# A change to a kernel

A Trainium2 kernel in raw Bass. Each change is traced through the code before it is run; then its result is given, and at the end why.

## The inputs

From the reference program:

~~~python
kernel_name = 'mk_early_fusion_d1_tok_img1024_r4_e3d413'
~~~

The reference program's inputs, by name, type and shape:

~~~text
x: float32 [32, 3, 96, 96]
txt: float32 [32, 32, 256]
L0_tok_g1: float32 [768]
L0_tok_b1: float32 [768]
L0_tok_W_mlp: float32 [768, 256]
L0_tok_b_mlp: float32 [256]
L0_tok_g2: float32 [256]
L0_tok_b2: float32 [256]
L0_attn_Wqkv: float32 [768, 256]
L0_attn_bqkv: float32 [768]
L0_attn_Wproj: float32 [256, 256]
L0_attn_bproj: float32 [256]
L0_ffn_w_gate: float32 [768, 256]
L0_ffn_w_up: float32 [768, 256]
L0_ffn_w_down: float32 [256, 768]
~~~

## The kernel

This version passes the check below. Parts that the changes do not touch are left out, as marked.

~~~python
from contextlib import ExitStack
import concourse.bass as bass
from concourse import mybir
P = 128
B, CH, IMG = 32, 3, 96
PS = 16
GRID = IMG // PS
N_IMG, N_TXT = GRID * GRID, 32
T = N_IMG + N_TXT
TOK = B * T
NT = TOK // P
D = 256
DC = D // P
PD = PS * PS * CH
KC = PD // P
HEADS, HD = 16, 16
# ... lines 17 to 19 left out
HALF_B = B // 2
TP = HALF_B * GRID
BG = 4
NBG = B // BG
GT = BG * T
# ... lines 25 to 30 stand in the diff
MRING = 4
MAGIC = 12582912.0
MAGIC16 = MAGIC / 65536.0
NEG = -1e30
LN_EPS, TOK_EPS = 1e-5, -1e-5
f32, bf16, f16 = mybir.dt.float32, mybir.dt.bfloat16, mybir.dt.float16
ALU, ACT, AX = mybir.AluOpType, mybir.ActivationFunctionType, mybir.AxisListType
class Chain:
    def __init__(self, eng, sem):
        self.eng, self.sem, self.n, self.more = eng, sem, 0, 0
    def __call__(self, ins):
        self.n += 1
        ins.then_inc(self.sem, 1)
# ... lines 44 to 49 left out
def program(nc, x, txt, g1, b1, W_mlp, b_mlp, g2, b2, Wqkv, bqkv, Wproj, bproj, w_gate, w_up, w_down,
            scratch, out):
    ctx = ExitStack()
    with ctx:
        def sb(name, shape, dt=f32):
            return ctx.enter_context(nc.sbuf_tensor(name, shape, dt))
        sems = {}
        def sem(name):
            if name not in sems:
                sems[name] = ctx.enter_context(nc.semaphore(name))
            return sems[name]
# ... lines 61 to 67 stand in the diff
        pick = sb("pick", [KROWS, T], bf16)
        zero = sb("zero", [T, 1])
        negm = sb("negm", [T, 2, PAIRS])
# ... lines 71 to 79 stand in the diff
        rs = sb("rs", [P, 5, NT])
        mxs = sb("mxs", [P, 64])
        g1c = sb("g1c", [P, KC])
        b1c = sb("b1c", [P, KC])
        wsc = sb("wsc", [P, 3, 2, 48])
        arena = sb("arena", [P, 39936])
        def at(byte, cols, dt=f32, rows=P):
            size = {f32: 4, bf16: 2, f16: 2}[dt]
            assert byte % 4 == 0 and byte + cols * size <= 39936 * 4
            v = arena[0:rows, byte // 4:(byte + cols * size) // 4]
            return v if dt == f32 else v.bitcast(dt)
# ... lines 91 to 94 left out
        w_tokg = at(84480, KC * D).rearrange("p (k d) -> p k d", k=KC)
        b1_e = at(90624, KC * TP).rearrange("p (k t) -> p k t", k=KC)
        y = [at(92928 + 6144 * t, GRID * D, rows=TP).rearrange("p (w d) -> p w d", w=GRID) for t in (0, 1)]
        g2_b, b2_b, bmlp_b, bias_b = (at(105216 + 1024 * k, D, rows=TP) for k in range(4))
# ... lines 99 to 124 stand in the diff
        upT = at(95232, DC * HID).rearrange("p (c o) -> p c o", c=DC)
        downT = at(101376, MC * D).rearrange("p (c o) -> p c o", c=MC)
        gate = at(0, MC * TOK).rearrange("p (m n) -> p m n", m=MC)
        sig = [at(52224 + 6528 * s, MC * GT).rearrange("p (m n) -> p m n", m=MC) for s in (0, 1)]
        up = at(107520, MC * TOK).rearrange("p (m n) -> p m n", m=MC)
        ps = ctx.enter_context(nc.psum_tensor("ps", [P, 8, 512], f32))
        def ps16(bank):
            return ps[:, bank, :].bitcast(bf16)
# ... lines 133 to 136 left out
        assert len(names) <= 64
        C = {n: sc[:, k:k + 1] for k, n in enumerate(names)}
        tok_groups = [(t, w) for t in (0, 1) for w in range(GRID)]
        LN1 = [(0, 8), (8, 17)]
# ... lines 141 to 156 stand in the diff
            V.tensor_copy(x8T[:, :, P * a:P * b],
                          ps16(n % 2)[:, 0:2 * P * (b - a)].rearrange("p (c n) -> p c n", c=DC)).then_inc(
# ... lines 159 to 161 left out
        def _(sp):
# ... lines 163 to 194 left out
            def fill(hp):
                s, m, row = hp % 2, hp // 4, 32 * (hp % 4)
                for c in range(4):
                    sp.dma_start(ks[s][32 * c:32 * c + 32, :], qk[1][c % 2][row:row + 32, m, :]).then_inc(
                        sem(f"qk_filled{s}"), 16)
                    for j in (0, 1):
                        sp.dma_start(qb[s][32 * c + 16 * j:32 * c + 16 * j + 16, j, :],
                                     qk[0][c // 2][row + 16 * j:row + 16 * j + 16, m, :]).then_inc(
                            sem(f"qk_filled{s}"), 16)
            sp.wait_ge(sem("qb_zeroed"), 2)
            sp.wait_ge(sem("qk_low"), 4)
            sp.wait_ge(sem("qk_high"), 4)
            fill(0)
# ... lines 208 to 222 stand in the diff
                    sem("stored"), 16)
            sp.wait_ge(sem("stored"), 16 * NT)
        @block.gpsimd
        def _(pool):
            chain = Chain(pool, sem("pool_chain"))
            def spread(v, rows):
                return v.rearrange("(a n) -> a n", a=1).broadcast_to([rows, v.shape[0]])
            for dst, src in ((g1c[:, :], g1), (b1c[:, :], b1)):
                v = src.rearrange("(a p c) -> c p a", a=2, c=CH)
                for c in range(CH):
                    pool.dma_start(dst[:, 2 * c:2 * c + 2], v[c], allow_slow_non_contiguous=True).then_inc(sem("param_in"), 16)
            for dst, src, rows in ((bmlp_b, b_mlp, TP), (g2_b, g2, TP), (b2_b, b2, TP), (bproj_b[:, :], bproj, P)):
                pool.dma_start(dst, spread(src, rows)).then_inc(sem("param_in"), 16)
            pool.dma_start(scratch[:, N_IMG:T, :], txt).then_inc(sem("txt_stored"), 16)
# ... lines 237 to 260 stand in the diff
            chain(pool.memset(mask_k[:, :, :], 0.0))
            chain(pool.affine_select(out=mask_k[0:T, :, :], in_=mask_k[0:T, :, :], compare_op=ALU.is_ge,
                                     fill=NEG, base=0, pattern=[[0, MRING * PAIRS], [1, T]],
                                     channel_multiplier=-1))
            chain(pool.memset(pick[:, :], 0.0))
            chain(pool.affine_select(out=pick[:, :], in_=pick[:, :], compare_op=ALU.not_equal, fill=1.0,
                                     base=0, pattern=[[-1, T]], channel_multiplier=1))
# ... lines 268 to 277 stand in the diff
                    sem("w_allmax"), 1)
                pool.wait_ge(sem("w_scale"), n + 1)
                chain(pool.tensor_scalar(raw, raw, C["i" + key], MAGIC, ALU.mult, ALU.add))
                if n == 0:
# ... lines 282 to 292 stand in the diff
                pool.wait_ge(sem("blk_scale"), k + 1)
                chain(pool.tensor_tensor(t, w, wsc[:, k, 1, :].unsqueeze(2).broadcast_to([P, 48, 32]), ALU.mult))
                chain(pool.tensor_scalar(wtmp, wtmp, 1.0, MAGIC, ALU.mult, ALU.add))
                chain(pool.tensor_scalar(wtmp, wtmp, 1.0, -MAGIC, ALU.mult, ALU.add))
                pool.tensor_tensor(w, t, wsc[:, k, 0, :].unsqueeze(2).broadcast_to([P, 48, 32]), ALU.mult).then_inc(
                    sem("ffn_w"), 1)
                pool.wait_ge(sem("ffn_w"), k + 1)
            def all_max(key, ready, n):
                pool.wait_ge(sem(ready), n)
                pool.partition_all_reduce(C[key], C[key], P, bass.bass_isa.ReduceOp.absmax).then_inc(
                    sem(f"{key}_all"), 1)
# ... lines 304 to 311 stand in the diff
                m, half = n // 2, n % 2
                which, tile = m % 2, m // 2
# ... lines 314 to 330 stand in the diff
                if not (isinstance(i, int) and i == 0 and k < 2):
                    pool.wait_ge(sem("mt_done"), UNITS * i + k - 1)
                n0, r, p = negm[:, s, :], negm_r[:, s, :], negm_p[:, s, :]
                zeros = zero[:, :].broadcast_to([T, PAIRS])
                chain(pool.tensor_tensor(p[:, 0:8], n0, zeros, ALU.add))
                chain(pool.tensor_tensor(r[:, 0:8], n0, p[:, 0:8], ALU.subtract))
# ... lines 337 to 363 stand in the diff
                pool.wait_ge(sem("gate_y"), n + 1)
                g = gate[:, :, GT * n:GT * (n + 1)]
                pool.tensor_scalar(g, g, 1.0, -MAGIC, ALU.mult, ALU.add).then_inc(sem("gate_int"), 1)
            all_max("am6", "h_max", 1)
            all_max("amu", "u_max", 1)
            pool.wait_ge(sem("rh"), 1)
            for n in range(NBG):
                g = gate[:, :, GT * n:GT * (n + 1)]
                pool.tensor_scalar(g, g, C["rh"], MAGIC, ALU.mult, ALU.add).then_inc(sem("hid_y"), 1)
            all_max("am7", "p_max", 1)
        @block.scalar
        def _(act):
# ... lines 376 to 388 left out
            for g in range(12):
# ... lines 390 to 398 left out
                b0 = 2 * (g % 2)
                act.activation(xT[g % 2].rearrange("p (a k) t -> p a (k t)", a=2),
                               ps[:, b0:b0 + 2, 0:3 * TP], ACT.Copy).then_inc(sem("xT"), 1)
# ... lines 402 to 404 left out
            act.wait_ge(sem("w_T"), 1)
            act.activation(wqkvT[:, 0, :], ps16(0)[:, 0:3 * D], ACT.Copy).then_inc(sem("wqkvT"), 1)
# ... lines 407 to 413 stand in the diff
                act.wait_ge(sem("rstd"), 5 + n)
                for t in range(a, b):
                    act.activation(x1[:, t, :], h[:, t, :], ACT.Identity, bias=rs[:, 4, t:t + 1],
                                   scale=rs[:, 3, t:t + 1]).then_inc(sem("x1"), 1)
            act.wait_ge(sem("ix"), 1)
            for a, b in QUADS:
                act.activation(x1[:, a:b, :], x1[:, a:b, :], ACT.Identity, bias=C["magic"],
                               scale=C["ix"]).then_inc(sem("x1_y"), 1)
            act.wait_ge(sem("qk_scale"), 1)
            for n in range(8):
# ... lines 424 to 428 left out
                    act.wait_ge(sem("qk_high"), n - 1)
                act.activation(qk32[n % 2].rearrange("p (a n) -> p a n", a=4),
# ... lines 431 to 441 stand in the diff
                if not (isinstance(i, int) and i == 0 and k < 2):
                    act.wait_ge(sem("pv_done"), UNITS * i + k - 1)
# ... lines 444 to 461 stand in the diff
                    out_o(0, k - 1)
            with act.Fori(1, TURNS) as i:
# ... lines 464 to 481 stand in the diff
                for t in range(a, b):
                    act.activation(x2[:, t, :], h[:, t, :], ACT.Identity, bias=rs[:, 4, t:t + 1],
                                   scale=rs[:, 3, t:t + 1]).then_inc(sem("x2"), 1)
            act.wait_ge(sem("ix2"), 1)
            for n, (a, b) in enumerate(TWOS):
                act.activation(x2[:, a:b, :], x2[:, a:b, :], ACT.Identity, bias=C["magic"],
# ... lines 488 to 494 stand in the diff
                g = gate[:, :, bass.ds(GT * n, GT)]
                act.activation(g, g, ACT.Identity, bias=C["magic"], scale=C["rg"]).then_inc(sem("gate_y"), 1)
            def sigmoid(n):
# ... lines 498 to 500 left out
                act.activation(sig[n % 2], gate[:, :, GT * n:GT * (n + 1)], ACT.Sigmoid,
                               scale=C["sg"]).then_inc(sem("sigm"), 1)
# ... lines 503 to 519 left out
                act.activation(g, g, ACT.Identity, bias=C["nmagic"]).then_inc(sem("hid_int"), 1)
                act.activation(u, u, ACT.Identity, bias=C["magic"], scale=C["ru"]).then_inc(sem("up_y"), 1)
# ... lines 522 to 524 left out
                act.activation(u, u, ACT.Identity, bias=C["nmagic"]).then_inc(sem("prod_int"), 1)
        @block.vector
        def _(dve):
# ... lines 528 to 556 left out
            V.tensor_tensor(w_tokg, w_tok, g1c[:, :].unsqueeze(2).broadcast_to([P, KC, D]), ALU.mult).then_inc(
# ... lines 558 to 560 left out
            chain(V.tensor_tensor(bias_b, ps[0:TP, 6, 0:D], bmlp_b, ALU.add))
            for n, (name, raw, key) in enumerate((("wqkv_in", qkv_raw, "qkv"), ("wproj_in", proj_raw, "proj"))):
# ... lines 563 to 569 stand in the diff
                dve.wait_ge(sem("w_allmax"), n + 1)
                scale(f"am{n}", "s" + key, "i" + key, 127.0, 1e-8).then_inc(sem("w_scale"), 1)
            for k in range(3):
# ... lines 573 to 577 left out
                V.reciprocal(inv, s).then_inc(sem("blk_scale"), 1)
# ... lines 579 to 613 left out
            V.tensor_reduce(C["am2"], mxs[:, 0:2], axis=AX.X, op=ALU.max).then_inc(sem("x1_max"), 1)
            dve.wait_ge(sem("am2_all"), 1)
            scale("am2", "sx", "ix", 127.0, 1e-8).then_inc(sem("ix"), 1)
            dve.wait_ge(sem("ix"), 1)
            chain(V.tensor_tensor(C["t0"], C["sx"], C["sqkv"], ALU.mult))
# ... lines 619 to 624 left out
            chain(V.reciprocal(C["if2"], C["t2"]))
            chain(V.tensor_tensor(C["sk"], C["t0"], C["f"], ALU.mult))
# ... lines 627 to 635 stand in the diff
                if n:
                    x8_out(dve, V, n - 1)
            x8_out(dve, V, len(QUADS) - 1)
# ... lines 639 to 648 left out
            def row_max(i, k):
# ... lines 650 to 653 left out
                V.tensor_reduce(negm[:, k % 2, :].rearrange("p (a r) -> p a r", a=2),
                                ps[0:T, b0:b0 + 2, 0:GT].rearrange("p a (r k) -> p a r k", k=T),
                                axis=AX.X, op=ALU.max, negate=True).then_inc(sem("negm"), 1)
            def place(i, k):
                dve.wait_ge(sem("mt_done"), UNITS * i + k + 1)
                if not (isinstance(i, int) and i == 0 and k < MRING):
                    dve.wait_ge(sem("st_done"), UNITS * i + k + 1 - MRING)
                r = ring(k)
                V.tensor_tensor(
# ... lines 663 to 712 stand in the diff
            V.tensor_reduce(C["am4"], mxs[:, 0:len(LN2)], axis=AX.X, op=ALU.max).then_inc(sem("x2_max"), 1)
            dve.wait_ge(sem("am4_all"), 1)
            scale("am4", "sx2", "ix2", 32767.0, 1e-12).then_inc(sem("ix2"), 1)
            for n, (a, b) in enumerate(TWOS):
                dve.wait_ge(sem("x2_T"), n + 1)
                V.tensor_scalar(x2T[:, :, P * a:P * b],
                                ps[:, n % 4, 0:2 * P * (b - a)].rearrange("p (c n) -> p c n", c=DC),
                                -MAGIC, None, ALU.add).then_inc(sem("x2T"), 1)
            def part_max(which, src, n, m):
                dve.wait_ge(sem(f"{which}_out"), 3 * n + m + 1)
                dve.wait_ge(sem("x2_max"), 1)
                V.tensor_reduce(mxs[:, bass.ds(3 * n + m, 1)], src[:, 2 * m:2 * m + 2, bass.ds(GT * n, GT)],
                                axis=AX.XY, op=ALU.max, apply_absolute_value=True).then_inc(
# ... lines 726 to 733 left out
                chain(V.tensor_scalar(C["t0"], C[mx], unit_scale, 1.0 / 32767.0, ALU.mult, ALU.mult))
                chain(V.tensor_scalar(C[s], C["t0"], 1e-12, None, ALU.max))
# ... lines 736 to 787 left out
        def _(pe):
            mm, tr = nc.tensor.matmul, nc.tensor.transpose
            pe.wait_ge(sem("ident"), 1)
# ... lines 791 to 806 left out
            for g in range(12):
# ... lines 808 to 812 left out
                for k in range(KC):
                    ins = mm(ps[0:TP, 4 + g % 2, 0:D], xT[g % 2][:, k, :], w_tokg[:, k, :], start=k == 0,
                             stop=k == KC - 1)
                ins.then_inc(sem("tok_mm"), 1)
            pe.wait_ge(sem("w_int"), 1)
            for c in range(DC):
# ... lines 819 to 829 stand in the diff
                pe.wait_ge(sem("x8"), n + 1)
                if n >= 2:
                    pe.wait_ge(sem("x8T"), n - 1)
                for t in range(a, b):
                    for c in range(DC):
                        ins = tr(ps16(n % 2)[:, P * (b - a) * c + P * (t - a):P * (b - a) * c + P * (t - a + 1)],
                                 x8[:, t, P * c:P * (c + 1)], ident16[:, :])
                ins.then_inc(sem("x8_T"), 1)
            pe.wait_ge(sem("x8T"), len(QUADS))
            pe.wait_ge(sem("wprojT"), 1)
# ... lines 840 to 856 left out
                    pe.wait_ge(sem("vals"), n - 7)
# ... lines 858 to 861 left out
                ins.then_inc(sem("v_mm"), 1)
            pe.wait_ge(sem("vals"), B // 2)
            pe.wait_ge(sem("masks"), 1)
# ... lines 865 to 880 left out
                    pe.wait_ge(sem("rows"), UNITS * i + k)
                tr(ps16(7)[MROW:KROWS, 0:T], negm_p[:, k % 2, :], ident16[0:T, 0:T]).then_inc(
                    sem("mt_done"), 1)
            def scores_T(i, k):
                s, j0 = k // 8, GT * (k % 8)
                pe.wait_ge(sem("rows"), UNITS * i + k + 1)
                if not (isinstance(i, int) and i == 0 and k < 1):
                    pe.wait_ge(sem("probs"), UNITS * i + k)
                for a in (0, 1):
                    mm(ps[0:T, 4 + a, 0:GT], pick[:, :], mask_k[:, ring(k), GT * a:GT * (a + 1)], start=True,
                       stop=False)
                    for b in (0, 1):
                        c0 = j0 + T * (2 * a + b)
                        ins = mm(ps[0:T, 4 + a, 2 * T * b:2 * T * (b + 1)].rearrange("p (j q) -> p j q", j=2),
# ... lines 895 to 911 stand in the diff
                    if lag <= k and k - lag < until:
                        f(i, k - lag)
                    elif k < lag and not isinstance(i, int):
# ... lines 915 to 922 left out
            pe.wait_ge(sem("probs"), UNITS * TURNS)
            pe.wait_ge(sem("o_out"), UNITS * TURNS)
            pe.wait_ge(sem("rows"), UNITS * TURNS)
            jobs = [(k, c, r) for k in (0, 1) for c in range(DC) for r in range(6)] + \
                   [(2, c, r) for c in range(MC) for r in range(DC)]
            for n in range(9):
                if n % 3 == 0:
                    pe.wait_ge(sem("ffn_w"), n // 3 + 1)
                if n >= 3:
                    pe.wait_ge(sem("ffnwT"), n - 2)
                for q in range(4):
                    k, c, r = jobs[4 * n + q]
# ... lines 935 to 949 stand in the diff
                if n >= 4:
                    pe.wait_ge(sem("x2T"), n - 3)
                for c in range(DC):
                    for t in range(a, b):
                        o = P * ((b - a) * c + t - a)
                        ins = tr(ps[:, n % 4, o:o + P], x2[:, t, P * c:P * (c + 1)], ident[:, :])
                ins.then_inc(sem("x2_T"), 1)
            pe.wait_ge(sem("x2T"), len(TWOS))
            pe.wait_ge(sem("ffnwT"), 9)
# ... lines 959 to 1002 left out
~~~

## The check

Each version is built for the chip and then run in the instruction-level simulator with its race detector on. The run must end, and the outputs must be finite and agree with the reference within bounds. A version can fail by a data race, a semaphore race, a deadlock, NaN or inf, wrong values, a read of memory that it has not written, or a refusal by the build. The simulator fills memory that was never written with NaN and refuses most reads of bytes that still belong to an earlier tile.

## Change 1, to the kernel above

~~~diff
--- before.py
+++ after.py
@@ -25,6 +25,8 @@
 PAIRS = 2 * BG
 UNITS = 16
 TURNS = HEADS // 4
+PIECES = 4
+VC = HD + 1
 MROW = 96
 MPARTS = 3
 KROWS = MROW + MPARTS * PAIRS
@@ -61,7 +63,7 @@
         h = sb("h", [P, NT, D])
         ffn_w = sb("ffn_w", [P, 3, 1536])
         wqkvT = sb("wqkvT", [P, DC, 3 * D], bf16)
-        wprojT = sb("wprojT", [P, TURNS, D], bf16)
+        wprojT = sb("wprojT", [P, DC, D], bf16)
         ident = sb("ident", [P, P])
         ident16 = sb("ident16", [P, P], bf16)
         bproj_b = sb("bproj_b", [P, D])
@@ -71,9 +73,6 @@
         negm_r = sb("negm_r", [T, 2, PAIRS])
         negm_p = sb("negm_p", [T, 2, MPARTS * PAIRS], bf16)
         qk_bias = sb("qk_bias", [P, 4])
-        v_bias = sb("v_bias", [P, TURNS])
-        v_sel = sb("v_sel", [P, 4])
-        v_rows = sb("v_rows", [P, 1])
         sc = sb("sc", [P, 64])
         st = sb("st", [P, NT * 6])
         mv = sb("mv", [P, NT, 2])
@@ -99,26 +98,27 @@
         qkv_raw = at(109312, 1536)
         proj_raw = at(115456, 512)
         qkv_int = at(117504, 1536, bf16).rearrange("p (r f) -> p r f", r=6)
-        proj_int = at(120576, 1024, bf16).rearrange("p (r h e) -> p r h e", r=2, e=32)
+        proj_int = at(120576, 512, bf16).rearrange("p (r f) -> p r f", r=2)
         x1 = at(0, NT * D).rearrange("p (t d) -> p t d", t=NT)
         x8 = at(18432, NT * D, bf16).rearrange("p (t d) -> p t d", t=NT)
         x8T = at(27136, DC * TOK, bf16).rearrange("p (c n) -> p c n", c=DC)
         qk32 = [at(4352 * k, 1088) for k in (0, 1)]
         qk = [[at(36864 + 8704 * (2 * a + b), 2 * TOK, f16).rearrange("p (m n) -> p m n", m=2)
                for b in (0, 1)] for a in (0, 1)]
-        vals = at(71680, B * D, rows=T).rearrange("p (b f) -> p b f", b=B)
-        qb = [at(104448 + 8704 * s, 2 * TOK, f16).rearrange("p (j n) -> p j n", j=2) for s in (0, 1)]
-        ks = [at(121856 + 4352 * s, TOK, f16) for s in (0, 1)]
-        pt = [at(130560 + 2176 * s, PAIRS * T, rows=T) for s in (0, 1)]
-        vst = at(149760, 512, rows=T).rearrange("p (s n) -> p s n", s=2)
+        vals = at(71680, B * HEADS * VC, rows=T).rearrange("p (b h e) -> p b h e", b=B, h=HEADS)
+        qb = [at(106496 + 8704 * s, 2 * TOK, f16).rearrange("p (j n) -> p j n", j=2) for s in (0, 1)]
+        ks = [at(123904 + 4352 * s, TOK, f16) for s in (0, 1)]
+        pt = [at(132608 + 2176 * s, PAIRS * T, rows=T) for s in (0, 1)]
+        rec = [at(136960 + 128 * s, 32, rows=T).rearrange("p (b j) -> p b j", j=2) for s in (0, 1)]
+        vbias_b = at(137472, D, rows=T)
         mask_q = at(151808, GT, bf16, rows=T)
         mask_k = at(152352, MRING * PAIRS * T, bf16, rows=KROWS).rearrange(
             "p (r n) -> p r n", r=MRING)
         own = at(156704, PAIRS * T, bf16)
-        ot = at(0, TURNS * TOK)
-        sums = at(134912, TOK)
+        ot = at(0, TURNS * B * 4 * VC, rows=T).rearrange("p (i b f) -> p i b f", i=TURNS, b=B)
         wtmp = at(143616, 1536)
-        o8 = at(36864, TURNS * TOK, bf16).rearrange("p (i n) -> p i n", i=TURNS)
+        oy = at(107520, B * D, rows=T).rearrange("p (c b f) -> p c b f", c=DC, b=B)
+        o8T = at(36864, DC * TOK, bf16).rearrange("p (c n) -> p c n", c=DC)
         x2 = at(54272, NT * D).rearrange("p (t d) -> p t d", t=NT)
         x2T = at(71680, DC * TOK).rearrange("p (c n) -> p c n", c=DC)
         gateT = at(89088, DC * HID).rearrange("p (c o) -> p c o", c=DC)
@@ -141,16 +141,26 @@
         LN2 = [(0, 5), (5, 9), (9, 13), (13, 17)]
         QUADS = [(0, 4), (4, 8), (8, 12), (12, 16), (16, 17)]
         TWOS = [(t, min(t + 2, NT)) for t in range(0, NT, 2)]
+        INV_AT = [(4 * p + 9) % UNITS for p in range(PIECES)]
+        SCALE_AT = [(4 * p + 10) % UNITS for p in range(PIECES)]
+        MAX_AT = [(4 * p + 12) % UNITS for p in range(PIECES)]
         def ring(k):
             return k % MRING
-        def shift_sums(sp, i):
-            sp.wait_ge(sem("o_out"), UNITS * (i + 1))
-            if i:
-                sp.wait_ge(sem("o_scaled"), i)
-            for g in range(4):
-                sp.dma_start(sums[32 * g:32 * g + 16, :],
-                             ot[32 * g + 16:32 * g + 32, TOK * i:TOK * (i + 1)]).then_inc(
-                    sem("sums_in"), 16)
+        def piece(i, p, a=0, b=HD):
+            hp, b0 = p // 2, (B // 2) * (p % 2)
+            v = ot[:, bass.ds(i, 1), b0:b0 + B // 2, 2 * VC * hp:2 * VC * (hp + 1)]
+            return v.rearrange("p i b (j e) -> p (i b) j e", e=VC)[:, :, :, a:b]
+        def piece_bias(i, p):
+            return vbias_b[:, bass.ds(4 * HD * i + 2 * HD * (p // 2), 2 * HD)].rearrange(
+                "p (j e) -> p j e", e=HD).unsqueeze(1).broadcast_to([T, B // 2, 2, HD])
+        def o_int(n, i):
+            b0, f0 = 2 * BG * n, 4 * HD * (i % 2)
+            return (ot[:, i, b0:b0 + 2 * BG, :].rearrange("p b (h e) -> p b h e", e=VC)[:, :, :, 0:HD],
+                    oy[:, i // 2, b0:b0 + 2 * BG, f0:f0 + 4 * HD].rearrange("p b (h e) -> p b h e", e=HD))
+        def o8_move(n):
+            return (o8T[:, :, GT * n:GT * (n + 1)], ps[:, 2 * (n % 2):2 * (n % 2) + 2, 0:GT])
+        def over(r):
+            return r.unsqueeze(3).broadcast_to([T, B // 2, 2, HD])
         def x8_out(dve, V, n):
             a, b = QUADS[n]
             dve.wait_ge(sem("x8_T"), n + 1)
@@ -208,15 +218,10 @@
             fill(1)
             sp.wait_ge(sem("qk_low"), 8)
             sp.wait_ge(sem("qk_high"), 8)
-            sp.wait_ge(sem("sums_set"), 1)
-            for i in range(TURNS):
-                if i:
-                    shift_sums(sp, i - 1)
+            for i in range(TURNS - 1):
                 for s in (0, 1):
-                    if i + 1 < TURNS:
-                        sp.wait_ge(sem("st_done"), UNITS * i + 8 * (s + 1))
-                        fill(2 * (i + 1) + s)
-            shift_sums(sp, TURNS - 1)
+                    sp.wait_ge(sem("st_done"), UNITS * i + 8 * (s + 1))
+                    fill(2 * (i + 1) + s)
             for t in range(NT):
                 sp.wait_ge(sem("final"), t + 1)
                 sp.dma_start(out.rearrange("b n d -> (b n) d")[P * t:P * (t + 1)], h[:, t, :]).then_inc(
@@ -237,24 +242,15 @@
             pool.dma_start(qk_bias[:, :], bqkv[0:2 * D].rearrange("(m p) -> p m", p=P),
                            allow_slow_non_contiguous=True).then_inc(
                 sem("bias_in"), 16)
-            chain(pool.memset(v_bias[:, :], 0.0))
-            for g in range(4):
-                pool.dma_start(v_bias[32 * g:32 * g + 16, :],
-                               bqkv[2 * D:3 * D].rearrange("(i g p) -> g p i", g=4, p=HD)[g],
-                               allow_slow_non_contiguous=True).then_inc(
-                    sem("bias_in"), 16)
+            pool.dma_start(vbias_b, spread(bqkv[2 * D:3 * D], T)).then_inc(sem("bias_in"), 16)
             chain(pool.memset(ident[:, :], 0.0))
             chain(pool.affine_select(out=ident[:, :], in_=ident[:, :], compare_op=ALU.not_equal, fill=1.0,
                                      base=0, pattern=[[-1, P]], channel_multiplier=1))
             pool.tensor_copy(ident16[:, :], ident[:, :]).then_inc(sem("ident"), 1)
+            chain(pool.memset(C["am3"], 0.0))
             pool.memset(C["magic"], MAGIC).then_inc(sem("consts"), 1)
             chain(pool.memset(zero[:, :], 0.0))
             pool.memset(C["nmagic"], -MAGIC).then_inc(sem("consts"), 1)
-            chain(pool.memset(v_sel[:, :], 1.0))
-            chain(pool.affine_select(out=v_sel[:, :], in_=v_sel[:, :], compare_op=ALU.is_ge, fill=0.0, base=0,
-                                     pattern=[[-32, 4]], channel_multiplier=1))
-            chain(pool.affine_select(out=v_sel[:, :], in_=v_sel[:, :], compare_op=ALU.is_ge, fill=0.0,
-                                     base=HD - 1, pattern=[[32, 4]], channel_multiplier=-1))
             chain(pool.memset(mask_q[:, :], 0.0))
             chain(pool.affine_select(out=mask_q[:, :], in_=mask_q[:, :], compare_op=ALU.is_ge, fill=NEG,
                                      base=0, pattern=[[0, BG], [-1, T]], channel_multiplier=1))
@@ -268,10 +264,12 @@
             chain(pool.memset(pick[MROW:KROWS, :], 1.0))
             chain(pool.memset(own[:, :], 0.0))
             for part in range(MPARTS):
-                chain(pool.affine_select(out=own[:, :], in_=own[:, :], compare_op=ALU.not_equal, fill=1.0,
+                ins = (pool.affine_select(out=own[:, :], in_=own[:, :], compare_op=ALU.not_equal, fill=1.0,
                                          base=-MROW - PAIRS * part, pattern=[[-1, PAIRS], [0, T]],
                                          channel_multiplier=1))
-            pool.memset(vst[:, :, :], 1.0).then_inc(sem("masks"), 1)
+                if part < MPARTS - 1:
+                    chain(ins)
+            ins.then_inc(sem("masks"), 1)
             for n, (key, raw) in enumerate((("qkv", qkv_raw), ("proj", proj_raw))):
                 pool.wait_ge(sem("w_max"), n + 1)
                 pool.partition_all_reduce(C[f"am{n}"], C[f"am{n}"], P, bass.bass_isa.ReduceOp.absmax).then_inc(
@@ -282,11 +280,8 @@
                     pool.tensor_scalar(qkv_int, raw.rearrange("p (r f) -> p r f", r=6), 1.0, -MAGIC,
                                        ALU.mult, ALU.add).then_inc(sem("w_int"), 1)
                 else:
-                    chain(pool.memset(proj_int, 0.0))
-                    for r in range(2):
-                        pool.tensor_scalar(proj_int[:, r, :, 0:HD],
-                                           raw[:, D * r:D * (r + 1)].rearrange("p (h e) -> p h e", e=HD),
-                                           1.0, -MAGIC, ALU.mult, ALU.add).then_inc(sem("w_int"), 1)
+                    pool.tensor_scalar(proj_int, raw.rearrange("p (r f) -> p r f", r=2), 1.0, -MAGIC,
+                                       ALU.mult, ALU.add).then_inc(sem("w_int"), 1)
             def ffn_weight(k):
                 w = ffn_w[:, k, :].rearrange("p (b e) -> p b e", e=32)
                 t = wtmp.rearrange("p (b e) -> p b e", e=32)
@@ -304,8 +299,11 @@
             all_max("bmx", "bias_max", 1)
             ffn_weight(0)
             ffn_weight(1)
+            ffn_weight(2)
             all_max("am2", "x1_max", 1)
             pool.wait_ge(sem("w_T"), 2)
+            pool.wait_ge(sem("h_in1"), 16)
+            pool.memset(vals[:, :, :, HD:VC], 1.0).then_inc(sem("ones"), 1)
             for s in (0, 1):
                 pool.memset(qb[s], 0.0).then_inc(sem("qb_zeroed"), 1)
             for n in range(8):
@@ -314,17 +312,6 @@
                 pool.wait_ge(sem("qk_f32"), n + 1)
                 pool.tensor_scalar(qk[which][0][:, tile, 1088 * half:1088 * (half + 1)], qk32[n % 2],
                                    1.0, 0.0, ALU.mult, ALU.add).then_inc(sem("qk_high"), 1)
-            pool.memset(sums, 1.0).then_inc(sem("sums_set"), 1)
-            def stage_values(i, k):
-                s, bg, j0 = k % 2, k % 8, 32 * (k // 8)
-                if not (isinstance(i, int) and i == 0 and k < 2):
-                    pool.wait_ge(sem("pv_done"), UNITS * i + k - 1)
-                pool.wait_ge(sem("vals"), B // 2)
-                pool.tensor_copy(
-                    vst[:, s, :].rearrange("p (b j e) -> p b j e", b=BG, j=2)[:, :, :, 0:HD],
-                    vals[:, BG * bg:BG * (bg + 1), :].rearrange("p b (t f) -> p b t f", t=TURNS)[
-                        :, :, bass.ds(i, 1), j0:j0 + 32].rearrange("p b t (j e) -> p b (t j) e", j=2)
-                ).then_inc(sem("vst_ready"), 1)
             def split_maxima(i, k):
                 s = k % 2
                 pool.wait_ge(sem("negm"), UNITS * i + k + 1)
@@ -337,27 +324,33 @@
                 chain(pool.tensor_tensor(p[:, 8:16], r[:, 0:8], zeros, ALU.add))
                 pool.tensor_tensor(p[:, 16:24], r[:, 0:8], p[:, 8:16], ALU.subtract).then_inc(
                     sem("negm_parts"), 1)
-            def scale_o(i):
-                pool.wait_ge(sem("sums_inv"), i)
-                pool.wait_ge(sem("sums_in"), 64)
-                pool.tensor_tensor(ot[:, bass.ds((i - 1) * TOK, TOK)], ot[:, bass.ds((i - 1) * TOK, TOK)],
-                                   sums, ALU.mult).then_inc(sem("o_scaled"), 1)
+            def scale_o(i, p):
+                pool.wait_ge(sem("rec"), PIECES * i + p + 1)
+                pool.wait_ge(sem("o_out"), 4)
+                o = piece(i, p)
+                pool.tensor_tensor(o, o, over(rec[p % 2]), ALU.mult).then_inc(sem("o_scaled"), 1)
+                pool.wait_ge(sem("o_scaled"), PIECES * i + p + 1)
+                pool.wait_ge(sem("bias_in"), 32)
+                pool.tensor_tensor(o, o, piece_bias(i, p), ALU.add).then_inc(sem("o_biased"), 1)
             for k in range(UNITS):
                 split_maxima(0, k)
-                if k >= 2:
-                    stage_values(0, k - 2)
+                for p in (0, 1):
+                    if k == SCALE_AT[p]:
+                        scale_o(0, p)
             with pool.Fori(1, TURNS) as i:
                 chain.enter(i, 3 * UNITS)
                 for k in range(UNITS):
                     split_maxima(i, k)
-                    stage_values(i - 1 if k < 2 else i, (k - 2) % UNITS)
-                    if k == 8:
-                        scale_o(i)
+                    for p in range(PIECES):
+                        if k == SCALE_AT[p]:
+                            scale_o(i if p < 2 else i - 1, p)
                 chain.leave(TURNS - 1, 3 * UNITS)
-            for k in (UNITS - 2, UNITS - 1):
-                stage_values(TURNS - 1, k)
-            ffn_weight(2)
-            all_max("am3", "o_max", TURNS)
+            scale_o(TURNS - 1, 2)
+            all_max("am3", "o_maxed", 1)
+            pool.wait_ge(sem("io"), 1)
+            for n in range(NBG // 2):
+                pool.tensor_scalar(o_int(n, 0)[1], o_int(n, 0)[0], C["io"][0:T], MAGIC, ALU.mult,
+                                   ALU.add).then_inc(sem("oy_pool"), 1)
             all_max("am4", "x2_max", 1)
             all_max("am5", "gate_max", 1)
             for n in range(NBG):
@@ -407,7 +400,7 @@
             act.activation(wqkvT[:, 1, :], ps16(1)[:, 0:3 * D], ACT.Copy).then_inc(sem("wqkvT"), 1)
             act.wait_ge(sem("w_T"), 2)
             act.activation(wprojT[:, :, :],
-                           ps16(2)[:, 0:1024].rearrange("p (i o) -> p i o", i=TURNS),
+                           ps16(2)[:, 0:DC * D].rearrange("p (c o) -> p c o", c=DC),
                            ACT.Copy).then_inc(sem("wprojT"), 1)
             for n, (a, b) in enumerate(LN1):
                 root(5 + n, P, a, b)
@@ -431,11 +424,12 @@
                                ps[:, 4 * (n % 2):4 * (n % 2) + 4, 0:GT], ACT.Identity,
                                bias=qk_bias[:, 2 * which + tile:2 * which + tile + 1],
                                scale=C["sk" if which else "sq"]).then_inc(sem("qk_f32"), 1)
+            act.wait_ge(sem("ones"), 1)
             for n in range(B // 2):
                 act.wait_ge(sem("v_mm"), n + 1)
-                act.activation(vals[:, 2 * n:2 * n + 2, :],
-                               ps[0:T, n % 8, :].rearrange("p (b f) -> p b f", b=2),
-                               ACT.Copy).then_inc(sem("vals"), 1)
+                act.activation(vals[:, 2 * n:2 * n + 2, :, 0:HD],
+                               ps[0:T, n % 8, :].rearrange("p (b h e) -> p b h e", b=2, e=HD),
+                               ACT.Copy, scale=C["sv"][0:T]).then_inc(sem("vals"), 1)
             def exps(i, k):
                 s = k % 2
                 act.wait_ge(sem("st_done"), UNITS * i + k + 1)
@@ -444,18 +438,13 @@
                 act.activation(pt[s].rearrange("p (a n) -> p a n", a=2), ps[0:T, 4:6, 0:GT], ACT.Exp,
                                scale=C["if2"][0:T]).then_inc(sem("probs"), 1)
             def out_o(i, k):
-                r = 64 * (k // 8)
+                hp, b0, c0 = k // 8, BG * (k % 8), 256 * (k % 2)
                 act.wait_ge(sem("pv_done"), UNITS * i + k + 1)
                 act.wait_ge(sem("v_mm"), B // 2)
-                act.activation(ot[r:r + 64, bass.ds(TOK * i + GT * (k % 8), GT)], ps[r:r + 64, 6, 0:GT],
-                               ACT.Copy).then_inc(sem("o_out"), 1)
-            def bias_o(i, a=0, b=TOK):
-                act.wait_ge(sem("o_scaled"), i)
-                act.wait_ge(sem("bias_in"), 80)
-                act.activation(ot[:, bass.ds((i - 1) * TOK + a, b - a)],
-                               ot[:, bass.ds((i - 1) * TOK + a, b - a)], ACT.Identity,
-                               bias=v_bias[:, bass.ds(i - 1, 1)], scale=C["sv"]).then_inc(sem("o_biased"), 1)
-            act.wait_ge(sem("bias_in"), 80)
+                act.activation(
+                    ot[:, bass.ds(i, 1), b0:b0 + BG, 2 * VC * hp:2 * VC * (hp + 1)].rearrange("p i b f -> p (i b) f"),
+                    ps[0:T, 6, c0:c0 + PAIRS * VC].rearrange("p (b f) -> p b f", b=BG),
+                    ACT.Copy).then_inc(sem("o_out"), 1)
             for k in range(UNITS):
                 exps(0, k)
                 if k:
@@ -464,18 +453,22 @@
                 for k in range(UNITS):
                     exps(i, k)
                     out_o(i - 1 if k == 0 else i, (k - 1) % UNITS)
-                    if k == 13:
-                        bias_o(i)
             out_o(TURNS - 1, UNITS - 1)
-            bias_o(TURNS)
-            act.wait_ge(sem("io"), 1)
-            for n, (a, b) in enumerate(QUADS):
-                o = ot.rearrange("p (i n) -> p i n", i=TURNS)[:, :, P * a:P * b]
-                act.activation(o, o, ACT.Identity, bias=C["magic"], scale=C["io"]).then_inc(sem("o_y"), 1)
             for n in range(9):
                 act.wait_ge(sem("ffnw_mm"), n + 1)
                 act.activation((gateT, upT, downT)[n // 3].rearrange("p c o -> p (c o)")[
                     :, 512 * (n % 3):512 * (n % 3 + 1)], ps[:, 4 + n % 3, :], ACT.Copy).then_inc(sem("ffnwT"), 1)
+            act.wait_ge(sem("io"), 1)
+            def o8_act(n):
+                act.wait_ge(sem("o8_T"), n + 1)
+                act.activation(o8_move(n)[0], o8_move(n)[1], ACT.Identity, bias=C["nmagic"]).then_inc(
+                    sem("o8_act"), 1)
+            for n in range(NBG // 2):
+                act.activation(o_int(n, 1)[1], o_int(n, 1)[0], ACT.Identity, bias=C["magic"][0:T],
+                               scale=C["io"][0:T]).then_inc(sem("oy_act"), 1)
+                if n:
+                    o8_act(2 * n - 1)
+            o8_act(NBG - 1)
             for n, (a, b) in enumerate(LN2):
                 root(7 + n, P, a, b)
                 act.wait_ge(sem("rstd"), 7 + n)
@@ -488,7 +481,7 @@
                                scale=C["ix2"]).then_inc(sem("x2_y"), 1)
             def out_ffn(which, dst, n, m, first):
                 act.wait_ge(sem(f"{which}_mm"), 3 * n + m + 1)
-                act.wait_ge(sem("o8"), len(QUADS))
+                act.wait_ge(sem("o8_T"), NBG)
                 act.activation(dst[:, 2 * m:2 * m + 2, bass.ds(GT * n, GT)], ps[:, 2 * m:2 * m + 2, 0:GT],
                                ACT.Copy).then_inc(sem(f"{which}_out"), 1)
             def gate_y(n):
@@ -563,7 +556,7 @@
                 dve.wait_ge(sem(name), 16)
                 V.tensor_reduce(C[f"am{n}"], raw, axis=AX.X, op=ALU.max, apply_absolute_value=True).then_inc(
                     sem("w_max"), 1)
-            dve.wait_ge(sem("bias_in"), 80)
+            dve.wait_ge(sem("bias_in"), 32)
             V.tensor_reduce(C["bmx"], qk_bias[:, :], axis=AX.X, op=ALU.max, apply_absolute_value=True).then_inc(
                 sem("bias_max"), 1)
             for n, key in enumerate(("qkv", "proj")):
@@ -627,9 +620,7 @@
             chain(V.tensor_scalar(C["sq"], C["sk"], 1.0 / HD ** 0.5, None, ALU.mult))
             chain(V.tensor_scalar(qk_bias[:, 0:2], qk_bias[:, 0:2], C["f"], 1.0 / HD ** 0.5, ALU.mult, ALU.mult))
             chain(V.tensor_scalar(qk_bias[:, 2:4], qk_bias[:, 2:4], C["f"], None, ALU.mult))
-            dve.wait_ge(sem("masks"), 1)
-            chain(V.tensor_reduce(v_rows[:, :], v_sel[:, :], axis=AX.X, op=ALU.add))
-            V.tensor_tensor(C["sv"], C["t0"], v_rows[:, :], ALU.mult).then_inc(sem("qk_scale"), 1)
+            V.tensor_tensor(C["sv"], C["sx"], C["sqkv"], ALU.mult).then_inc(sem("qk_scale"), 1)
             for n, (a, b) in enumerate(QUADS):
                 dve.wait_ge(sem("x1_y"), n + 1)
                 V.tensor_scalar(x8[:, a:b, :], x1[:, a:b, :], -MAGIC, None, ALU.add).then_inc(sem("x8"), 1)
@@ -663,50 +654,67 @@
                     mask_k[MROW:KROWS, r, :].rearrange("p (r q) -> p r q", q=T),
                     ps16(7)[MROW:KROWS, 0:T].unsqueeze(1).broadcast_to([MPARTS * PAIRS, PAIRS, T]),
                     own[MROW:KROWS, :].rearrange("p (r q) -> p r q", q=T), ALU.mult).then_inc(sem("rows"), 1)
-            def sums_inv(i):
-                dve.wait_ge(sem("sums_in"), 64 * i)
-                V.reciprocal(sums, sums).then_inc(sem("sums_inv"), 1)
-            def o_max(i):
-                dve.wait_ge(sem("o_biased"), i)
+            def sums_inv(i, p):
+                dve.wait_ge(sem("o_out"), UNITS * i + 4 * (p + 1))
+                if not (isinstance(i, int) and i == 0 and p < 2):
+                    dve.wait_ge(sem("o_scaled"), PIECES * i + p - 1)
+                V.reciprocal(rec[p % 2].unsqueeze(3), piece(i, p, HD, VC)).then_inc(sem("rec"), 1)
+            def o_max(i, p):
+                dve.wait_ge(sem("o_biased"), PIECES * i + p + 1)
                 dve.wait_ge(sem("x1_max"), 1)
-                V.tensor_reduce(mxs[:, bass.ds(i - 1, 1)], ot[:, bass.ds((i - 1) * TOK, TOK)], axis=AX.X,
+                V.tensor_reduce(mxs[0:T, bass.ds(PIECES * i + p, 1)], piece(i, p), axis=AX.XYZ,
                                 op=ALU.max, apply_absolute_value=True).then_inc(sem("o_max"), 1)
             for k in range(UNITS):
                 row_max(0, k)
                 if k:
                     place(0, k - 1)
+                for p in (0, 1):
+                    if k == INV_AT[p]:
+                        sums_inv(0, p)
+                if k == MAX_AT[0]:
+                    o_max(0, 0)
             with dve.Fori(1, TURNS) as i:
                 for k in range(UNITS):
                     row_max(i, k)
                     place(i - 1 if k == 0 else i, (k - 1) % UNITS)
-                    if k == 6:
-                        sums_inv(i)
-                    if k == 15:
-                        o_max(i)
+                    for p in range(PIECES):
+                        if k == INV_AT[p]:
+                            sums_inv(i if p < 2 else i - 1, p)
+                        if k == MAX_AT[p]:
+                            o_max(i if p < 1 else i - 1, p)
             place(TURNS - 1, UNITS - 1)
-            dve.wait_ge(sem("sums_in"), 64 * TURNS)
-            last = ot[:, (TURNS - 1) * TOK:TURNS * TOK]
-            V.reciprocal(sums, sums).then_inc(sem("sums_inv"), 1)
-            dve.wait_ge(sem("sums_inv"), TURNS)
-            V.tensor_tensor(last, last, sums, ALU.mult).then_inc(sem("o_scaled"), 1)
-            dve.wait_ge(sem("o_biased"), TURNS)
-            chain(V.tensor_reduce(mxs[:, TURNS - 1:TURNS], last, axis=AX.X, op=ALU.max,
-                                  apply_absolute_value=True))
-            dve.wait_ge(sem("o_max"), TURNS - 1)
-            V.tensor_reduce(C["am3"], mxs[:, 0:TURNS], axis=AX.X, op=ALU.max).then_inc(sem("o_max"), 1)
+            n, (i, p) = PIECES * TURNS, (TURNS - 1, PIECES - 1)
+            sums_inv(i, 2)
+            o_max(i, 1)
+            sums_inv(i, p)
+            dve.wait_ge(sem("rec"), n)
+            o = piece(i, p)
+            dve.wait_ge(sem("o_biased"), n - 1)
+            V.tensor_tensor(o, o, over(rec[p % 2]), ALU.mult).then_inc(sem("o_scaled"), 1)
+            dve.wait_ge(sem("o_scaled"), n)
+            V.tensor_tensor(o, o, piece_bias(i, p), ALU.add).then_inc(sem("o_biased"), 1)
+            o_max(i, 2)
+            o_max(i, p)
+            dve.wait_ge(sem("o_max"), n)
+            V.tensor_reduce(C["am3"][0:T], mxs[0:T, 0:n], axis=AX.X, op=ALU.max).then_inc(sem("o_maxed"), 1)
             dve.wait_ge(sem("am3_all"), 1)
             scale("am3", "so", "io", 127.0, 1e-8).then_inc(sem("io"), 1)
             dve.wait_ge(sem("io"), 1)
+            def o8_dve(n):
+                dve.wait_ge(sem("o8_T"), n + 1)
+                V.tensor_scalar(*o8_move(n), -MAGIC, None, ALU.add).then_inc(sem("o8_dve"), 1)
+            for n in range(NBG // 2):
+                for i in (2, 3):
+                    V.tensor_scalar(o_int(n, i)[1], o_int(n, i)[0], C["io"][0:T], MAGIC, ALU.mult,
+                                    ALU.add).then_inc(sem("oy_dve"), 1)
+                if n:
+                    o8_dve(2 * n - 2)
+            o8_dve(NBG - 2)
             chain(V.tensor_tensor(C["sop"], C["so"], C["sproj"], ALU.mult))
-            otv = ot.rearrange("p (i n) -> p i n", i=TURNS)
-            for n, (a, b) in enumerate(QUADS):
-                dve.wait_ge(sem("o_y"), n + 1)
-                V.tensor_scalar(o8[:, :, P * a:P * b], otv[:, :, P * a:P * b], -MAGIC, None, ALU.add).then_inc(
-                    sem("o8"), 1)
             for n, (a, b) in enumerate(LN2):
                 for t in range(a, b):
                     dve.wait_ge(sem("proj_mm"), t + 1)
-                    V.scalar_tensor_tensor(h[:, t, :], ps[:, t % 4, 0:D], C["sop"], h[:, t, :], ALU.mult,
+                    V.scalar_tensor_tensor(h[:, t, :], ps[:, 4 + t % 4, 0:D], C["sop"], h[:, t, :], ALU.mult,
                                            ALU.add).then_inc(sem("h2"), 1)
                 dve.wait_ge(sem("h2"), b)
                 layer_norm(n, 7, a, b, "x2", x2, n)
@@ -819,11 +827,11 @@
                 for r in range(6):
                     ins = tr(ps16(c)[:, P * r:P * (r + 1)], qkv_int[:, r, P * c:P * (c + 1)], ident16[:, :])
             ins.then_inc(sem("w_T"), 1)
-            pe.wait_ge(sem("w_int"), 3)
-            for i in range(TURNS):
+            pe.wait_ge(sem("w_int"), 2)
+            for c in range(DC):
                 for r in range(2):
-                    ins = tr(ps16(2)[:, D * i + P * r:D * i + P * (r + 1)],
-                             proj_int[:, r, 4 * i:4 * i + 4, :].rearrange("p h e -> p (h e)"), ident16[:, :])
+                    ins = tr(ps16(2)[:, D * c + P * r:D * c + P * (r + 1)], proj_int[:, r, P * c:P * (c + 1)],
+                             ident16[:, :])
             ins.then_inc(sem("w_T"), 1)
             pe.wait_ge(sem("wqkvT"), 2)
             for n, (a, b) in enumerate(QUADS):
@@ -895,17 +903,16 @@
                                  ks[s][:, c0:c0 + T], qb[s][:, :, c0:c0 + T], start=False, stop=b == 1)
                 ins.then_inc(sem("st_done"), 1)
             def values(i, k):
-                hp = k // 8
+                hp, c0 = k // 8, 256 * (k % 2)
                 pe.wait_ge(sem("probs"), UNITS * i + k + 1)
-                pe.wait_ge(sem("vst_ready"), UNITS * i + k + 1)
-                if not (isinstance(i, int) and i == 0 and k < 1):
-                    pe.wait_ge(sem("o_out"), UNITS * i + k)
+                if not (isinstance(i, int) and i == 0 and k < 2):
+                    pe.wait_ge(sem("o_out"), UNITS * i + k - 1)
                 for b in range(BG):
                     for j in (0, 1):
                         r = 2 * b + j
-                        ins = mm(ps[32 * (2 * hp + j):32 * (2 * hp + j) + 32, 6, T * b:T * (b + 1)],
-                                 vst[:, k % 2, 32 * r:32 * r + 32], pt[k % 2][:, T * r:T * (r + 1)],
-                                 start=True, stop=True)
+                        ins = mm(ps[0:T, 6, c0 + VC * r:c0 + VC * (r + 1)], pt[k % 2][:, T * r:T * (r + 1)],
+                                 vals[:, BG * (k % 8) + b, bass.ds(4 * i + 2 * hp + j, 1), :].rearrange(
+                                     "p h e -> p (h e)"), start=True, stop=True)
                 ins.then_inc(sem("pv_done"), 1)
             def step(i, k, until=UNITS):
                 for f, lag in ((scores, 0), (maxima, 1), (scores_T, 3), (values, 4)):
@@ -935,15 +942,32 @@
                     w = ffn_w[:, k, :].rearrange("p (r f) -> p r f", r=DC if k == 2 else 6)
                     ins = tr(ps[:, 4 + n % 3, P * q:P * (q + 1)], w[:, r, P * c:P * (c + 1)], ident[:, :])
                 ins.then_inc(sem("ffnw_mm"), 1)
-            for n, (a, b) in enumerate(QUADS):
-                pe.wait_ge(sem("o8"), n + 1)
-                for t in range(a, b):
+            pe.wait_ge(sem("ffnwT"), 9)
+            t = 0
+            for n in range(NBG + 1):
+                if n < NBG:
+                    if n % 2 == 0:
+                        pe.wait_ge(sem("oy_act"), n // 2 + 1)
+                        pe.wait_ge(sem("oy_pool"), n // 2 + 1)
+                        pe.wait_ge(sem("oy_dve"), n + 2)
+                    if n >= 2:
+                        pe.wait_ge(sem(("o8_dve", "o8_act")[n % 2]), n // 2)
+                    for c in range(DC):
+                        for b in range(BG):
+                            ins = tr(ps[:, 2 * (n % 2) + c, T * b:T * (b + 1)],
+                                     oy[:, c, BG * n + b, :], ident[0:T, 0:T])
+                    ins.then_inc(sem("o8_T"), 1)
+                if n:
+                    pe.wait_ge(sem(("o8_act", "o8_dve")[n % 2]), (n + 1) // 2)
+                while n and t < NT and P * (t + 1) <= GT * n:
                     if t >= 4:
                         pe.wait_ge(sem("h2"), t - 3)
-                    for i in range(TURNS):
-                        ins = mm(ps[:, t % 4, 0:D], o8[:, i, P * t:P * (t + 1)], wprojT[:, i, :], start=i == 0,
-                                 stop=i == TURNS - 1)
+                    for c in range(DC):
+                        ins = mm(ps[:, 4 + t % 4, 0:D], o8T[:, c, P * t:P * (t + 1)], wprojT[:, c, :],
+                                 start=c == 0, stop=c == DC - 1)
                     ins.then_inc(sem("proj_mm"), 1)
+                    t += 1
+            assert t == NT
             pe.wait_ge(sem("h2"), NT)
             for n, (a, b) in enumerate(TWOS):
                 pe.wait_ge(sem("x2_y"), n + 1)
~~~

### Trace

1. Hunks in order.
   - Constants: `PIECES = 4`, `VC = 17`.
   - `wprojT` becomes [P, DC, D]; `v_bias`, `v_sel`, `v_rows` go.
   - Arena: `vals` gets 17 columns per head; `qb`, `ks`, `pt` move; `rec`, `vbias_b`, `oy`, `o8T` are new; `vst`, `sums`, `o8` go; `ot` has tokens on partitions.
   - Helpers: `INV_AT`, `SCALE_AT`, `MAX_AT`, `piece`, `o_int`, `o8_move`, `over`.
   - SP: sums DMAs go, fills stay.
   - Pool: one `vbias_b` DMA, `am3` memset, `masks` moved to the last `affine_select`, one `proj_int` write, `ffn_weight(2)` earlier, ones memset, `scale_o` by piece, `oy_pool`.
   - ACT: `vals` scaled by `sv`, `out_o` from halves of bank 6, `oy_act`, `o8_act`.
   - DVE: `sums_inv`, `o_max` by piece, tail, `oy_dve`, `o8_dve`; projection read from banks 4 to 7.
   - PE: projection weight transposes, `values` with operands swapped, output transposes in banks 0 to 3 interleaved with the projection.

2. Does the new arena collide? T = 68. `vals` is 32·16·17·4 = 34816 bytes, 71680 to 106496. `qb` ends at 123904, `ks` at 132608, `pt` at 136960, `rec` at 137216, `vbias_b` at 138496. `wtmp` starts at 143616, `mask_q` at 151808. `ot` is 4·32·68·4 = 34816, below `o8T` at 36864, which ends at 45568. `oy` is 107520 to 140288, covering `vbias_b` and `pt`, but it is written only after `io`, which follows every `o_max`. Printed buffers in use together are disjoint. Lines 91-94 are left out and nothing is read from them.

3. Overwrites of early buffers: `vals` now reaches into `g2_b` and `b2_b`. The ones memset follows `all_max("am2", "x1_max", 1)`, `w_T` at 2 and `h_in1` at 16. The increment of `h_in1` is in left-out lines. `qb` covers `proj_int` (to 121600), whose last reader is counted by `w_T` at 2.

4. Counts: `w_int` is now 1 + 1, and PE waits 1 then 2. `bias_in` is two DMAs, 32, and every reader asks for 32. `masks` loses its DVE wait. Who then orders DVE's read of `own` in `place`? PE keeps `pe.wait_ge(sem("masks"), 1)` before the `maxima` that raises `mt_done`, and `place` waits on `mt_done`. Ordered through PE.

5. Pieces: `INV_AT` = 9, 13, 1, 5; `SCALE_AT` = 10, 14, 2, 6; `MAX_AT` = 12, 0, 4, 8. Piece p covers units 4p to 4p+3, and `sums_inv` waits `UNITS * i + 4 * (p + 1)`.
   - i = 0: pieces 0 and 1 are inverted.
   - Middle, i = 1: (0,2), (0,3), (1,0), (1,1).
   - After the loop: (3,2), (3,3).

   `rec` totals 16. `o_scaled` is 15 from Pool plus one from DVE after `o_biased` 15. `o_max` totals 16: (0,0), then four per trip for three trips, then (3,1), (3,2), (3,3). At k = 9 DVE needs o_out 4, which PE's step 7 supplies. No cycle here.

6. Layout and legality: `values` picks head 4i+2hp+j, as `fill(2(i+1)+s)` does. `o_int` places it at chunk i//2, column 64(i%2), which matches the transposed `wprojT`. `piece` has free dims 16, 2, 16, three in all. Merging the size-1 `i` has a precedent in the removed `stage_values`, which merged `(t j)` with t of size 1. DVE takes no second PSUM input anywhere new.

7. Bank 6: `values` writes `c0 = 256 * (k % 2)` and waits only `o_out >= UNITS * i + k - 1`, so unit k may be written while ACT copies unit k-1 from the other half. The Trainium skill's PSUM page says that a TensorE write and a ScalarE read of one bank and quadrant at once collide, even at different columns. In time, `exps(k)` raises `probs`, then ACT runs `out_o(k-1)`, a short copy. PE must first run `scores_T(k+1)`, six matmuls behind the same `probs` count, before `values(k)`. The bytes are disjoint and the overlap depends on the schedule. This remains a possible fault, one that needs a bank-wide check or unlucky timing.

8. Is the same bank safe for accumulation? Each matmul has `start=True, stop=True`, and clearing bits leaves data, so earlier results stay.

9. FFN transposes: PE waits `probs`, `o_out` and `rows` at 64 before writing banks 4 to 6. ACT reaches the copies after its last `out_o` and no longer waits on `io` first. `ffn_w` reaches 3 early. This part runs.

10. Output loop, PE against DVE.
    - n = 0: waits `oy_act` 1, `oy_pool` 1, `oy_dve` 2; o8_T becomes 1.
    - n = 1: o8_T 2; waits `o8_dve` 1, given by `o8_dve(0)`; t = 0, 1 (256 ≤ 272).
    - n = 2: waits `oy_act` 2, `oy_pool` 2, `oy_dve` 4, `o8_dve` 1; o8_T 3; waits `o8_act` 1; t = 2, 3 (512 ≤ 544).
    - n = 3: waits `o8_act` 1; o8_T 4; waits `o8_dve` 2, given by `o8_dve(2)`, which needs only o8_T 3. Then `P * (t + 1) <= GT * n` with t = 4 is 640 ≤ 816, so the tile is taken, and `if t >= 4: pe.wait_ge(sem("h2"), t - 3)` waits for h2 at 1.

11. Who raises `h2`? The `scalar_tensor_tensor` in the LN2 loop on DVE. It stands after the whole `o8_dve` sequence: `o8_dve(0)`, `(2)`, `(4)` in the loop, then `o8_dve(NBG - 2)`. `o8_dve(4)` waits `o8_T` at 5. The fifth o8_T comes from PE at n = 4, behind the h2 wait. PE waits h2 ≥ 1 with o8_T at 4; DVE waits o8_T ≥ 5 with h2 at 0. Could another increment of `h2` exist in left-out lines? `dve.wait_ge(sem("h2"), b)` directly after tiles up to b, and `pe.wait_ge(sem("h2"), NT)`, account for exactly 17 increments by this loop, none earlier.

12. Can another engine release it? ACT runs `o8_act(3)` at o8_T 4 and then `o8_act(5)` waits for 6. Pool ends `oy_pool` and waits `am4`. Neither raises `h2` or `o8_T`. The cycle closes on every schedule. The removed loop had DVE produce all `o8` pieces without any PE transpose, so its h2 wait was harmless.

13. Weighing: the bank 6 overlap comes earlier in the run but is only possible. The cycle of PE on `h2` and DVE on `o8_T` is certain. The forecast is that the run stops in the output projection, at tile 4, with a deadlock.

Verdict before the run: it deadlocks (chance of passing: 3 in 100).

### Result

The version failed with a data race.

~~~text
PsumBankConflict: PSUM bank conflict (core 0): Activation READ(ps) and the earlier PE WRITE(ps) both use PSUM bank 6, partitions 0-31, and nothing orders them: the earlier instruction is PE instruction #420 and engine Activation is only synchronized with PE instructions through #402.
Prior Instruction I-3597 :  PE Matmult wait:S[probs]>=2 out=[dt.float32@ps_set+3328:[[4096, 68], [1, 17]]] in=[dt.float32@arena_set+19008:[[39936, 68], [1, 17]], dt.float32@arena_set+33696:[[39936, 68], [1, 68]]] start_tensor_calc=True stop_tensor_calc=True tile_size=(128, 128) tile_position=(0, 0) 
Current Instruction I-1086 : ACT Activation wait:S[v_mm]>=16 out=[dt.float32@arena_set:[[39936, 68], [68, 4], [1, 34]]] in=[dt.float32@ps_set+3072:[[4096, 68], [1, 136]], 0, 1, 0] func=ActivationFunctionType.Copy  update:S[o_out]++1
~~~

## Trying a fix

Step 7 located this fault in bank 6: PE's `values` writes one half while ACT's `out_o` reads the other, its wait one unit short. A bank-wide wait is needed. Steps 10 to 12 show the hidden `h2`/`o8_T` cycle, so here tiles from `t` = 4 on are moved behind the last transposes.

~~~diff
--- before.py
+++ after.py
@@ -906,6 +906,6 @@
                 hp, c0 = k // 8, 256 * (k % 2)
                 pe.wait_ge(sem("probs"), UNITS * i + k + 1)
-                if not (isinstance(i, int) and i == 0 and k < 2):
-                    pe.wait_ge(sem("o_out"), UNITS * i + k - 1)
+                if not (isinstance(i, int) and i == 0 and k < 1):
+                    pe.wait_ge(sem("o_out"), UNITS * i + k)
                 for b in range(BG):
                     for j in (0, 1):
@@ -960,5 +960,5 @@
                 if n:
                     pe.wait_ge(sem(("o8_act", "o8_dve")[n % 2]), (n + 1) // 2)
-                while n and t < NT and P * (t + 1) <= GT * n:
+                while n and t < NT and P * (t + 1) <= GT * n and (t < 4 or n == NBG):
                     if t >= 4:
                         pe.wait_ge(sem("h2"), t - 3)
~~~

Unit k now writes bank 6 only after all k earlier copies. `out_o(k - 1)` needs `scores_T(k)`, which PE issues before `values(k)`, so no cycle arises. Tiles 0 to 3 stay interleaved; the other thirteen need `h2` only when `o8_T` is 8, which releases DVE. At `n == NBG` the bound reaches 2176, so `t` ends at 17. The remaining risk is another race or wrong value in the unexecuted tail, whose printed counts and arena lifetimes agree. Chance of passing: 80 in 100.

The patched version passed the check.

The run confirms that both edits together end the run with correct outputs; the patched version was not run on a chip. No run tested the `t < 4` hunk alone, and the deadlock itself was not observed. "one unit short" does not fit unit 1 of the first turn, the unit whose write the message reports, which had no `o_out` wait. The patch cures both, giving up the bank 6 overlap and the interleaving of tiles 4 to 11 with the transposes.

## Why change 1 failed

The deciding rule is the one on the Trainium skill's PSUM page that step 7 cites: a TensorE write and a ScalarE read collide per bank and quadrant, disjoint columns included. A chip would be harmed whenever the two overlap. Before the change, `values` waited `o_out` at `UNITS * i + k`, so each copy ended before the next write.

For the output loop the rule is that a wait must not stand ahead of an increment on which its own release depends. The removed loop kept it, because DVE made all of `o8` without a PE transpose.

The trace in hindsight. Step 7 found the pair and the rule, then called it a fault that needs "a bank-wide check or unlucky timing". It argued from a short copy and six intervening matmuls. Duration orders nothing: between two engines only a wait or a draining barrier does. Reading `k < 2` for unit 1 shows that no `o_out` wait exists there at all.

Step 13 then ranked the overlap below the deadlock as "only possible". A missing order is present on every schedule, and unit 1 of the first turn precedes the projection.

The deadlock of steps 10 to 12 follows from the printed waits, but the failing run stopped earlier, so it was not seen. The patched version lacks it: only tiles 0 to 3, which wait for no `h2`, are issued before the last transposes.

To carry over. When two engines use different columns of one PSUM bank, as in double-buffering by column halves, check each pair of their accesses, reads and writes alike, by bank and quadrant. Count it as ordered only if a wait or a draining barrier orders it, never because one side is short.
